# A change to a kernel

A Trainium2 kernel in Tile for eight cores. Each change is traced through the code before it is run; then its result is given, and at the end why.

## The inputs

From the reference program:

~~~python
kernel_name = 'mk_xattn_ffn_d1_seqx_r4_b990bf'
~~~

The reference program's inputs, by name, type and shape, before any split over the cores:

~~~text
x: bfloat16 [4, 512, 512]
ctx_2048: bfloat16 [4, 1024, 512]
L0_xattn_Wq: bfloat16 [512, 512]
L0_xattn_Wg: bfloat16 [512, 512]
L0_xattn_bg: bfloat16 [512]
L0_xattn_Wkv: bfloat16 [1024, 512]
L0_xattn_Wo: bfloat16 [512, 512]
L0_ffn_Wr: bfloat16 [512, 8]
L0_ffn_We: bfloat16 [8, 512, 512]
L0_ffn_be: bfloat16 [8, 512]
~~~

## The kernel

This version passes the check below.

~~~python
import contextlib
from concourse import bass, mybir
from concourse.libnrt import (
    PhysicalAddress,
    get_dma_mask_from_physical,
    logical_to_physical_core_id,
)
BF = mybir.dt.bfloat16
F32 = mybir.dt.float32
AF = mybir.ActivationFunctionType
ALU = mybir.AluOpType
WARM = 16
WARM2 = 6
EPS2_HI = 134.0 * 2.0**-26
def input_shard_spec():
    return {
        "x": (("core_a", "core_b"), "hbm", None),
        "ctx_2048": (("core_a", "core_b"), "hbm", None),
    }
def kernel(tc, ins, outs):
    ET = mybir.EngineType
    with tc.manual_schedule(engines={ET.PE, ET.Activation, ET.DVE, ET.SP, ET.Pool}):
        _body(tc, ins, outs)
def _body(tc, ins, outs):
    nc = tc.nc
    out = outs[0]
    x, ctx = ins["x"], ins["ctx_2048"]
    Wq, Wg, bg = ins["L0_xattn_Wq"], ins["L0_xattn_Wg"], ins["L0_xattn_bg"]
    Wkv, Wo = ins["L0_xattn_Wkv"], ins["L0_xattn_Wo"]
    Wr, We, be = ins["L0_ffn_Wr"], ins["L0_ffn_We"], ins["L0_ffn_be"]
    groups = [list(range(8))]
    with (
        tc.sbuf_pool(name="const", bufs=1) as cp,
        tc.sbuf_pool(name="work", bufs=2) as wp,
        tc.psum_pool(name="ps", bufs=4) as pp,
        contextlib.ExitStack() as es,
    ):
        def mm_tile(shape, name):
            return pp.tile(shape, F32, tag="mm", bufs=4, name=name)
        def tp_tile(shape, name, dt=BF):
            return pp.tile(shape, dt, tag="tp", bufs=2, name=name)
        wkT = cp.tile([128, 4, 512], BF, name="wkT")
        wvT = cp.tile([128, 4, 512], BF, name="wvT")
        wqT = cp.tile([128, 4, 512], BF, name="wqT")
        wgT = cp.tile([128, 4, 512], BF, name="wgT")
        xT = cp.tile([128, 4, 256], BF, name="xT")
        woT = cp.tile([128, 4, 512], BF, name="woT")
        ctxT = cp.tile([128, 4, 512], BF, name="ctxT")
        ctx_sb = cp.tile([128, 4, 512], BF, name="ctx_sb")
        x_sb = cp.tile([128, 2, 512], BF, name="x_sb")
        wo_sb = cp.tile([128, 4, 512], BF, name="wo_sb")
        we_sb = [cp.tile([128, 4, 512], BF, name=f"we_sb{e}") for e in range(8)]
        wr_sb = cp.tile([128, 4, 8], BF, name="wr_sb")
        be_sb = cp.tile([16, 512], BF, name="be_sb")
        bg4 = cp.tile([4, 128], BF, name="bg4")
        def rows(ap):
            return ap.rearrange("(j p) d -> p j d", p=128)
        def load_T(dst, src, r0, r1, d0=0):
            nc.sync.dma_start(out=dst[:, :, d0 : d0 + r1 - r0], in_=src[r0:r1, :], transpose=True)
        ctx_r = rows(ctx[0])
        nc.sync.dma_start(out=ctx_sb[:, 0, :], in_=ctx_r[:, 0, :])
        nc.scalar.dma_start(out=ctx_sb[:, 1, :], in_=ctx_r[:, 1, :])
        load_T(wkT, Wkv, 0, 256)
        load_T(wkT, Wkv, 256, 512, 256)
        load_T(wvT, Wkv, 512, 1024)
        load_T(xT, x[0], 0, 256)
        load_T(wqT, Wq, 0, 512)
        load_T(wgT, Wg, 0, 512)
        load_T(woT, Wo, 0, 512)
        nc.sync.dma_start(out=wo_sb[:], in_=rows(Wo))
        def load_expert(e, after=None):
            ld = nc.sync.dma_start(out=we_sb[e][:], in_=rows(We[e]))
            if after is not None:
                tc.add_manual_dep(
                    ld.ins, after.ins.name,
                    mybir.DependencyInfo(mybir.DependencyClass.Sync, mybir.DependencyReason.DATA),
                    reason="the exchange goes first on the DMA engines")
        ident = cp.tile([128, 128], BF, name="ident")
        ones = cp.tile([128, 128], BF, name="ones")
        mhalf = cp.tile([128, 1], F32, name="mhalf")
        nc.vector.memset(ones[:], 1.0)
        nc.vector.memset(mhalf[:], -0.5)
        nc.gpsimd.affine_select(
            out=ident[:], in_=ones[:], compare_op=ALU.is_equal, fill=0.0, base=0,
            pattern=[[-1, 128]], channel_multiplier=1,
        )
        nc.gpsimd.dma_start(out=ctx_sb[:, 2:4, :], in_=ctx_r[:, 2:4, :])
        bd = cp.tile([128, 4, 128], BF, name="bd")
        ksc = cp.tile([128, 64], BF, name="ksc")
        nc.vector.memset(ksc[:], 0.0)
        nc.vector.memset(bd[:], 0.0)
        eps_p = cp.tile([2, 32], BF, name="eps_p")
        nc.vector.memset(eps_p[:], 2e-6 - EPS2_HI)
        nc.vector.memset(eps_p[0:1, :], EPS2_HI)
        va = [cp.tile([128, 16, 33], BF, name=f"va{s}") for s in range(4)]
        for s in range(4):
            nc.gpsimd.memset(va[s][:, :, 32:33], 1.0)
        nmean_w = cp.tile([128, 128], BF, name="nmean_w")
        nc.vector.memset(nmean_w[:], -1.0 / 512.0)
        mean_w = cp.tile([128, 1], BF, name="mean_w")
        nc.vector.memset(mean_w[:], 1.0 / 512.0)
        wrx = cp.tile([128, 4, 18], BF, name="wrx")
        nc.vector.memset(wrx[:, :, 8:9], 1.0 / 512.0)
        nc.vector.memset(wrx[:, :, 17:18], 0.0)
        nc.gpsimd.memset(be_sb[:], 0.0)
        nc.sync.dma_start(out=be_sb[0:8, :], in_=be[:, :])
        nc.gpsimd.dma_start(out=x_sb[:, 0, :], in_=rows(x[0])[:, 0, :])
        hsel = cp.tile([16, 16, 32], BF, name="hsel")
        nc.gpsimd.tensor_copy(out=hsel[:], in_=ident[0:16, 0:16].unsqueeze(2).to_broadcast([16, 16, 32]))
        sel = cp.tile([16, 8, 128], BF, name="sel")
        nc.gpsimd.tensor_copy(out=sel[:], in_=ident[0:16, 8:16].unsqueeze(2).to_broadcast([16, 8, 128]))
        nc.gpsimd.dma_start(out=x_sb[:, 1, :], in_=rows(x[0])[:, 1, :])
        warm = mm_tile([128, 128], "warm")
        for _ in range(WARM):
            nc.tensor.matmul(warm[:], lhsT=ones[:], rhs=ones[:], start=True, stop=True)
        dve_pid = nc.vector.partition_id()
        def evac(eng, dst, src):
            if eng == "v":
                nc.vector.tensor_copy(out=dst, in_=src)
            else:
                nc.scalar.copy(out=dst, in_=src)
        def transpose_rows(src, dst, eng):
            ps = tp_tile([128, 4, 128], "tp_ps")
            for dt in range(4):
                nc.tensor.transpose(ps[:, dt, :], src[:, dt * 128 : dt * 128 + 128], ident[:])
            evac(eng, dst, ps[:])
        chunks = [(0, 0, 256), (0, 256, 256), (1, 0, 256), (1, 256, 128), (1, 384, 64), (1, 448, 64)]
        mark = cp.tile([128, 1], F32, name="mark")
        kva = cp.tile([128, 8, 132], BF, name="kva")
        allr = [cp.tile([128, 7, n], BF, name=f"allr{c}") for c, (t, f0, n) in enumerate(chunks)]
        kvpool = tc.psum_pool(name="kvpool", bufs=1)
        kp_ = kvpool.__enter__()
        kvps = kp_.tile([128, 4, 33], F32, name="kvps")
        def k_mm(s, kp=None, f0=0, n=512):
            kp = kp or mm_tile([128, 512], "kp")
            for dt in range(4):
                nc.tensor.matmul(
                    kp[:, f0 : f0 + n], lhsT=ctxT[:, dt, s * 128 : s * 128 + 128], rhs=wkT[:, dt, f0 : f0 + n],
                    start=dt == 0, stop=dt == 3)
            return kp
        def k_exp(kp):
            ek = wp.tile([128, 512], BF, name="ek")
            nc.scalar.activation(ek[:], kp[:], AF.Exp)
            return ek
        def k_ev(kp):
            return k_phi(kp, k_exp(kp))
        def k_phi(kp, ek):
            rk = wp.tile([128, 512], BF, name="rk")
            nc.vector.tensor_scalar(out=rk[:], in0=ek[:], scalar1=1.0, scalar2=None, op0=ALU.min)
            kf = wp.tile([128, 512], BF, name="kf", bufs=4)
            nc.vector.scalar_tensor_tensor(out=kf[:], in0=kp[:], scalar=0.0, in1=rk[:], op0=ALU.max, op1=ALU.add)
            return kf
        def v_tile(s):
            vp = mm_tile([128, 16, 32], "vp")
            for dt in range(4):
                nc.tensor.matmul(vp[:], lhsT=ctxT[:, dt, s * 128 : s * 128 + 128], rhs=wvT[:, dt, :], start=dt == 0, stop=dt == 3)
            nc.scalar.copy(out=va[s][:, :, 0:32], in_=vp[:])
        def kv_acc(s, kf):
            for g in range(4):
                for j in range(4):
                    h = 4 * g + j
                    nc.tensor.matmul(
                        kvps[32 * j : 32 * j + 32, g, :], lhsT=kf[:, h * 32 : h * 32 + 32], rhs=va[s][:, h, :],
                        start=(s == 0 and g == 0), stop=(s == 3), skip_group_check=True,
                    )
        mv = cp.tile([128, 2, 2], F32, name="mv")
        mr3 = cp.tile([128, 2, 3], BF, name="mr3")
        xcT = cp.tile([128, 4, 256], BF, name="xcT")
        xnT = cp.tile([128, 4, 256], BF, name="xnT")
        sums = cp.tile([128, 2], F32, name="sums")
        nmean = cp.tile([128, 1], F32, name="nmean")
        def mean_parts(t):
            nc.gpsimd.tensor_copy(out=mr3[:, t, 0:1], in_=mv[:, t, 0:1])
            nc.gpsimd.tensor_tensor(out=mr3[:, t, 1:2], in0=mv[:, t, 0:1], in1=mr3[:, t, 0:1], op=ALU.subtract)
        def rstd(t):
            with nc.allow_low_precision("rstd is a matmul operand"):
                nc.gpsimd.tensor_tensor(out=mr3[:, t, 2:3], in0=mv[:, t, 1:2], in1=mhalf[:], op=ALU.pow)
        def stats_dve(t):
            st = wp.tile([128, 6], F32, name="bn_st")
            nc.vector.bn_stats(out=st[:], in_=x_sb[:, t, :])
            nc.vector.bn_aggr(out=mv[:, t, :], in_=st[:])
            mean_parts(t)
            nc.gpsimd.tensor_scalar_add(mv[:, t, 1:2], mv[:, t, 1:2], 1e-5)
            rstd(t)
        def sum_act(t):
            junk = wp.tile([128, 512], BF, name="junk")
            nc.scalar.activation(junk[:], x_sb[:, t, :], AF.Identity, accum_out=sums[:, 0:1])
            nc.gpsimd.tensor_scalar(out=nmean[:], in0=sums[:, 0:1], scalar1=-1.0 / 512.0, scalar2=None, op0=ALU.mult)
            nc.gpsimd.tensor_scalar(out=mv[:, t, 0:1], in0=sums[:, 0:1], scalar1=1.0 / 512.0, scalar2=None, op0=ALU.mult)
            mean_parts(t)
        def var_act(t):
            junk = wp.tile([128, 512], BF, name="junk")
            nc.scalar.activation(junk[:], x_sb[:, t, :], AF.Square, bias=nmean[:], scale=1.0, accum_out=sums[:, 1:2])
            nc.gpsimd.tensor_scalar(
                out=mv[:, t, 1:2], in0=sums[:, 1:2], scalar1=1.0 / 512.0, scalar2=1e-5, op0=ALU.mult, op1=ALU.add)
            rstd(t)
        def spread_stats(t):
            sp = tp_tile([128, 2, 128], "sp", F32)
            for i in range(2):
                nc.tensor.matmul(sp[:, 0, :], lhsT=mr3[:, t, i : i + 1].to_broadcast([128, 128]), rhs=ident[:], start=i == 0, stop=i == 1)
            nc.tensor.matmul(sp[:, 1, :], lhsT=mr3[:, t, 2:3].to_broadcast([128, 128]), rhs=ident[:], start=True, stop=True)
            rb = wp.tile([128, 128], BF, name="rb")
            nc.scalar.copy(out=rb[:], in_=sp[:, 1, :])
            return sp, rb
        def normalize(t, sp_rb):
            sp, rb = sp_rb
            ts = slice(t * 128, t * 128 + 128)
            nc.vector.tensor_tensor(
                out=xcT[:, :, ts], in0=xT[:, :, ts], in1=sp[:, 0, :].unsqueeze(1).to_broadcast([128, 4, 128]), op=ALU.subtract)
            nc.vector.tensor_tensor(
                out=xnT[:, :, ts], in0=xcT[:, :, ts], in1=rb[:].unsqueeze(1).to_broadcast([128, 4, 128]), op=ALU.mult)
        transpose_rows(ctx_sb[:, 0, :], ctxT[:, :, 0:128], "v")
        transpose_rows(ctx_sb[:, 1, :], ctxT[:, :, 128:256], "a")
        kp0 = k_mm(0, None, 0, 256)
        transpose_rows(ctx_sb[:, 2, :], ctxT[:, :, 256:384], "v")
        kp1 = k_mm(1, None, 0, 256)
        transpose_rows(ctx_sb[:, 3, :], ctxT[:, :, 384:512], "a")
        stats_dve(0)
        kp2 = k_mm(2, None, 0, 256)
        k_mm(0, kp0, 256, 256)
        ek0 = k_exp(kp0)
        kf0 = k_phi(kp0, ek0)
        k_mm(1, kp1, 256, 256)
        ek1 = k_exp(kp1)
        kf1 = k_phi(kp1, ek1)
        sum_act(1)
        k_mm(2, kp2, 256, 256)
        ek2 = k_exp(kp2)
        kf2 = k_phi(kp2, ek2)
        var_act(1)
        nc.gpsimd.dma_start(out=bg4[:], in_=bg.rearrange("(g p) -> g p", p=128))
        nc.gpsimd.dma_start(out=wr_sb[:], in_=rows(Wr))
        kp3 = k_mm(3)
        ek3 = k_exp(kp3)
        n0 = spread_stats(0)
        normalize(0, n0)
        v_tile(0)
        kf3 = k_phi(kp3, ek3)
        v_tile(1)
        n1 = spread_stats(1)
        normalize(1, n1)
        v_tile(2)
        kv_acc(0, kf0)
        kv_acc(1, kf1)
        v_tile(3)
        kv_acc(2, kf2)
        qf = cp.tile([128, 4, 256], BF, name="qf")
        th = cp.tile([128, 4, 256], BF, name="th")
        def q_mm(g2, ggs, qp=None):
            qp = qp or mm_tile([128, 2, 256], "qp")
            for gg in ggs:
                g = g2 * 2 + gg
                for dt in range(4):
                    nc.tensor.matmul(qp[:, gg, :], lhsT=wqT[:, dt, g * 128 : g * 128 + 128], rhs=xnT[:, dt, :], start=dt == 0, stop=dt == 3)
            return qp
        def q_exp(qp):
            eq = wp.tile([128, 2, 256], BF, name="eq")
            nc.scalar.activation(eq[:], qp[:], AF.Exp)
            return eq
        def q_phi(g2, qp, eq):
            rq = wp.tile([128, 2, 256], BF, name="rq")
            nc.vector.tensor_scalar(out=rq[:], in0=eq[:], scalar1=1.0, scalar2=None, op0=ALU.min)
            nc.vector.scalar_tensor_tensor(out=qf[:, 2 * g2 : 2 * g2 + 2, :], in0=qp[:], scalar=0.0, in1=rq[:], op0=ALU.max, op1=ALU.add)
        def g_mm(g2, ggs, gp=None):
            gp = gp or mm_tile([128, 2, 256], "gp")
            for gg in ggs:
                for dt in range(4):
                    nc.tensor.matmul(
                        gp[:, gg, :], lhsT=wgT[:, dt, (g2 * 2 + gg) * 128 : (g2 * 2 + gg) * 128 + 128], rhs=xnT[:, dt, :],
                        start=dt == 0, stop=dt == 3)
            return gp
        def g_tanh(g, gp):
            nc.scalar.activation(th[:, g, :], gp[:, g % 2, :], AF.Tanh, bias=bgT[:, g : g + 1], scale=0.5)
        woc = cp.tile([128, 4, 512], BF, name="woc")
        def center(g, eng):
            if eng == "a":
                nc.scalar.activation(woc[:, g, :], woT[:, g, :], AF.Identity, bias=ncm[:, g, :], scale=1.0)
            else:
                e = nc.vector if eng == "v" else nc.gpsimd
                e.tensor_scalar(out=woc[:, g, :], in0=woT[:, g, :], scalar1=ws[:, g, 8:9], scalar2=None, op0=ALU.subtract)
        qp0 = q_mm(0, [0, 1])
        eq0 = q_exp(qp0)
        kv_acc(3, kf3)
        kvc = cp.tile([128, 4, 33], BF, name="kvc")
        nc.vector.tensor_copy(out=kvc[:], in_=kvps[:])
        kvpool.__exit__(None, None, None)
        cc = es.enter_context(tc.collective(
            replica_groups=groups, shared_outs=[kva[:]] + [a[:] for a in allr], sems=1 + len(chunks)))
        inc = cc.remote_dma_broadcast_einops(
            kva[:], kvc[:].rearrange("p g e -> p (g e)"), remote_sem=cc.sems[0], repeat="R p f -> S p R f")
        sent = nc.gpsimd.memset(mark[:], 0.0)
        cc.wait_inc(cc.sems[0], inc, acquire=[kva[:]])
        load_expert(0, sent)
        for e in range(1, 8):
            load_expert(e)
        qp1 = q_mm(1, [0, 1])
        eq1 = q_exp(qp1)
        bgT = cp.tile([128, 4], F32, name="bgT")
        bps = tp_tile([128, 4], "bps")
        nc.tensor.transpose(bps[:], bg4[:], ident[0:4, 0:4])
        nc.scalar.mul(bgT[:], bps[:], 0.5)
        cps = tp_tile([128, 8], "cps", F32)
        for dt in range(4):
            nc.tensor.matmul(cps[:], lhsT=nmean_w[:], rhs=wr_sb[:, dt, :], start=dt == 0, stop=dt == 3)
        wrc = wp.tile([128, 4, 8], F32, name="wrc")
        nc.vector.tensor_tensor(
            out=wrc[:], in0=wr_sb[:], in1=cps[:].unsqueeze(1).to_broadcast([128, 4, 8]), op=ALU.add)
        nc.vector.tensor_copy(out=wrx[:, :, 0:8], in_=wrc[:])
        nc.vector.tensor_tensor(out=wrx[:, :, 9:17], in0=wrc[:], in1=wrx[:, :, 0:8], op=ALU.subtract)
        q_phi(0, qp0, eq0)
        wms = tp_tile([128, 4, 18], "wms", F32)
        for g in range(4):
            for o in range(4):
                nc.tensor.matmul(
                    wms[:, g, :], lhsT=wo_sb[:, o, g * 128 : g * 128 + 128], rhs=wrx[:, o, :],
                    start=g == 0 and o == 0, stop=o == 3, skip_group_check=True)
        ws = cp.tile([128, 4, 9], F32, name="ws")
        wow = cp.tile([128, 4, 18], BF, name="wow")
        ncm = cp.tile([128, 4, 1], F32, name="ncm")
        nc.vector.tensor_reduce(
            out=ws[:], in_=wms[:].rearrange("p g (k c) -> p g c k", k=2), axis=mybir.AxisListType.X, op=ALU.add)
        nc.gpsimd.tensor_scalar(out=ncm[:], in0=ws[:, :, 8:9], scalar1=-1.0, scalar2=None, op0=ALU.mult)
        nc.gpsimd.tensor_copy(out=wow[:, :, 0:9], in_=ws[:])
        nc.gpsimd.tensor_tensor(out=wow[:, :, 9:18], in0=ws[:], in1=wow[:, :, 0:9], op=ALU.subtract)
        center(0, "p")
        center(1, "a")
        gp0 = g_mm(0, [0, 1])
        g_tanh(0, gp0)
        g_tanh(1, gp0)
        gp1 = g_mm(1, [0])
        q_phi(1, qp1, eq1)
        center(3, "p")
        kvs = cp.tile([128, 4, 33], BF, name="kvs")
        pair = (dve_pid // 2) * 2
        nc.vector.tensor_tensor(
            out=kvs[:].rearrange("p g e -> p (g e)"), in0=kva[:, bass.ds(pair, 1), :].rearrange("p o f -> p (o f)"),
            in1=kva[:, bass.ds(pair + 1, 1), :].rearrange("p o f -> p (o f)"), op=ALU.add)
        for j in range(4):
            p = slice(32 * j, 32 * j + 32)
            nc.vector.tensor_scalar(
                out=ksc[p, j : j + 61 : 20], in0=kvs[p, :, 32:33].rearrange("p g o -> p (g o)"),
                scalar1=2.0, scalar2=None, op0=ALU.mult)
        for j in range(4):
            p = slice(32 * j, 32 * j + 32)
            evac("v", bd[p, :, 32 * j : 32 * j + 32], kvs[p, :, 0:32])
        oppool = tc.psum_pool(name="oppool", bufs=1)
        op_ = oppool.__enter__()
        ops = [op_.tile([128, 512], F32, name=f"op{t}") for t in range(2)]
        agT = cp.tile([128, 4, 256], BF, name="agT")
        def recip_z():
            dn = tp_tile([128, 2, 16], "dn", F32)
            nc.tensor.matmul(
                dn[:].rearrange("p t h -> p (t h)"), lhsT=ones[0:2, :], rhs=eps_p[:], start=True, stop=False, skip_group_check=True)
            for t in range(2):
                for g in range(4):
                    nc.tensor.matmul(
                        dn[:, t, :], lhsT=qf[:, g, t * 128 : t * 128 + 128], rhs=ksc[:, g * 16 : g * 16 + 16],
                        start=False, stop=g == 3, skip_group_check=True)
            zr = wp.tile([128, 2, 16], BF, name="zr")
            with nc.allow_low_precision("z is a matmul operand"):
                nc.vector.reciprocal(out=zr[:], in_=dn[:])
            return zr
        def transpose_z(zr):
            zps = tp_tile([16, 2, 128], "zps")
            for t in range(2):
                nc.tensor.transpose(zps[:, t, :], zr[:, t, :], ident[:])
            zT = wp.tile([16, 256], BF, name="zT")
            nc.scalar.copy(out=zT[:], in_=zps[:].rearrange("h t s -> h (t s)"))
            return zT
        def att_num(h):
            num = mm_tile([128, 2, 256], "num")
            for gg in range(2):
                nc.tensor.matmul(num[:, gg, :], lhsT=bd[:, 2 * h + gg, :], rhs=qf[:, 2 * h + gg, :], start=True, stop=True)
            return num
        def att_gate(h, num):
            tg = wp.tile([128, 2, 256], F32, name="tg")
            nc.vector.scalar_tensor_tensor(
                out=tg[:], in0=th[:, 2 * h : 2 * h + 2, :], scalar=1.0, in1=num[:], op0=ALU.add, op1=ALU.mult)
            return tg
        def att_zb(h, zT):
            zb = mm_tile([128, 2, 256], "zb")
            for gg in range(2):
                g = 2 * h + gg
                nc.tensor.matmul(
                    zb[:, gg, :], lhsT=hsel[:, 4 * g : 4 * g + 4, :].rearrange("k h e -> k (h e)"), rhs=zT[:], start=True, stop=True)
            return zb
        def att_z(h, tg, zb):
            nc.vector.tensor_tensor(out=agT[:, 2 * h : 2 * h + 2, :], in0=tg[:], in1=zb[:], op=ALU.mult)
        x2ps = [op[:].rearrange("p (o s) -> p o s", s=128) for op in ops]
        x2Ts, lgs, rss, lgps, sqs = {}, {}, {}, {}, {}
        def lg_x(t):
            lgps[t] = tp_tile([128, 18], "lg", F32)
            for dt in range(4):
                nc.tensor.matmul(
                    lgps[t][:], lhsT=xT[:, dt, t * 128 : t * 128 + 128], rhs=wrx[:, dt, :], start=dt == 0, stop=False)
        def lg_a(t):
            for g in range(4):
                nc.tensor.matmul(lgps[t][:], lhsT=agT[:, g, t * 128 : t * 128 + 128], rhs=wow[:, g, :], start=False, stop=g == 3)
        def o_proj(t, h):
            for o in range(4):
                for g in (2 * h, 2 * h + 1):
                    nc.tensor.matmul(
                        x2ps[t][:, o, :], lhsT=woc[:, g, o * 128 : o * 128 + 128], rhs=agT[:, g, t * 128 : t * 128 + 128],
                        start=g == 0 and o == 0, stop=g == 3, skip_group_check=True)
        def add_x(t):
            x2T = wp.tile([128, 4, 128], BF, name="x2T")
            nc.vector.tensor_tensor(out=x2T[:], in0=x2ps[t], in1=xcT[:, :, t * 128 : t * 128 + 128], op=ALU.add)
            x2Ts[t] = x2T
        def square(t):
            sq = wp.tile([128, 4, 128], BF, name="sq")
            nc.scalar.activation(sq[:], x2Ts[t][:], AF.Square)
            sqs[t] = sq
        def var(t):
            vps = tp_tile([128, 1], "vps", F32)
            for o in range(4):
                nc.tensor.matmul(vps[:], lhsT=sqs[t][:, o, :], rhs=mean_w[:], start=o == 0, stop=o == 3)
            ve = wp.tile([128, 1], F32, name="bn_ve")
            nc.vector.tensor_scalar_add(ve[:], vps[:], 1e-5)
            rs = wp.tile([128, 1], F32, name="bn_rs")
            nc.gpsimd.tensor_tensor(out=rs[:], in0=ve[:], in1=mhalf[:], op=ALU.pow)
            rss[t] = rs
        def residual(t):
            for o in range(4):
                nc.tensor.matmul(
                    ops[t][:, o * 128 : o * 128 + 128], lhsT=x2Ts[t][:, o, :], rhs=ident[:],
                    start=o == 0, stop=False, skip_group_check=True)
        zr = recip_z()
        num0 = att_num(0)
        tg0 = att_gate(0, num0)
        zT = transpose_z(zr)
        g_mm(1, [1], gp1)
        g_tanh(2, gp1)
        g_tanh(3, gp1)
        center(2, "a")
        zb0 = att_zb(0, zT)
        att_z(0, tg0, zb0)
        num1 = att_num(1)
        tg1 = att_gate(1, num1)
        zb1 = att_zb(1, zT)
        lg_x(0)
        lg_x(1)
        o_proj(0, 0)
        o_proj(1, 0)
        att_z(1, tg1, zb1)
        gts, gbs = {}, {}
        def router(t):
            lg = wp.tile([128, 9], F32, name="lgs")
            nc.vector.tensor_reduce(
                out=lg[:], in_=lgps[t][:].rearrange("p (k c) -> p c k", k=2), axis=mybir.AxisListType.X, op=ALU.add)
            lgs[t] = lg
            lg = lgs[t][:, 0:8]
            m8 = wp.tile([128, 8], F32, name="m8")
            nc.vector.max(out=m8[:], in_=lg)
            lc = wp.tile([128, 8], F32, name="lc")
            nc.vector.tensor_scalar(out=lc[:], in0=lg, scalar1=m8[:, 0:1], scalar2=None, op0=ALU.subtract)
            yield
            nc.vector.memset(m8[:, 2:8], 3.0e38)
            mr = wp.tile([128, 8], F32, name="mr")
            nc.vector.match_replace(out=mr[:], in_to_replace=m8[:], in_values=lg, imm_value=-3.0e38)
            yield
            rs = rss[t]
            ex = wp.tile([128, 8], F32, name="ex")
            nc.scalar.activation(ex[:], lc[:], AF.Exp, scale=rs[:])
            yield
            ge = wp.tile([128, 8], F32, name="ge")
            sm = wp.tile([128, 1], F32, name="sm")
            nc.vector.scalar_tensor_tensor(out=ge[:], in0=mr[:], scalar=-2.9e38, in1=ex[:], op0=ALU.is_lt, op1=ALU.mult, accum_out=sm[:])
            rsm = wp.tile([128, 1], F32, name="rsm")
            nc.vector.reciprocal(out=rsm[:], in_=sm[:])
            g16 = wp.tile([128, 16], BF, name="g16")
            gt = wp.tile([128, 8], F32, name="gt")
            nc.vector.tensor_scalar(out=g16[:, 0:8], in0=ge[:], scalar1=rsm[:], scalar2=None, op0=ALU.mult)
            nc.vector.tensor_scalar(out=g16[:, 8:16], in0=ge[:], scalar1=rsm[:], scalar2=rs[:], op0=ALU.mult, op1=ALU.mult)
            if t == 0:
                nc.vector.tensor_scalar(out=gt[:], in0=ge[:], scalar1=rsm[:], scalar2=rs[:], op0=ALU.mult, op1=ALU.mult)
            gts[t], gbs[t] = gt, g16
            yield
        def gates_tr(t):
            gtp = tp_tile([16, 128], "gtp")
            nc.tensor.transpose(gtp[:], gbs[t][:], ident[:])
            gT = wp.tile([16, 128], BF, name="gT")
            nc.scalar.copy(out=gT[:], in_=gtp[:])
            gTs[t] = gT
        def bias_acc(t):
            nc.tensor.matmul(ops[t][:], lhsT=gTs[t][:], rhs=be_sb[:], start=False, stop=False, skip_group_check=True)
        gTs, gbcs, gxs = {}, [cp.tile([128, 8, 128], BF, name=f"gbc{t}") for t in range(2)], {}
        g_dram = nc.dram_tensor([8, 128], BF)
        def spread(t, h):
            gp = tp_tile([128, 4, 128], "gbp", F32)
            for e in range(4):
                nc.tensor.matmul(gp[:, e, :], lhsT=sel[:, 4 * h + e, :], rhs=gTs[t][:], start=True, stop=True)
            nc.scalar.copy(out=gbcs[t][:, 4 * h : 4 * h + 4, :], in_=gp[:])
        def scale_in(t, e):
            gx = wp.tile([128, 4, 128], BF, name="gx", bufs=12)
            nc.vector.tensor_tensor(
                out=gx[:], in0=x2Ts[t][:], in1=gbcs[t][:, e, :].unsqueeze(1).to_broadcast([128, 4, 128]), op=ALU.mult)
            gxs[t, e] = gx
        def acc_mm(t, e, f0=0, n=512):
            for dt in range(4):
                nc.tensor.matmul(
                    ops[t][:, f0 : f0 + n], lhsT=gxs[t, e][:, dt, :], rhs=we_sb[e][:, dt, f0 : f0 + n],
                    start=False, stop=(e == 7 and dt == 3), skip_group_check=True)
        res = [cp.tile([128, n], BF, name=f"res{c}") for c, (t, f0, n) in enumerate(chunks)]
        chain = []
        def exp_mm(e, between=None):
            ep = mm_tile([128, 512], "ep")
            for dt in range(4):
                if dt == 3 and between is not None:
                    between()
                nc.tensor.matmul(ep[:], lhsT=x2Ts[0][:, dt, :], rhs=we_sb[e][:, dt, :], start=dt == 0, stop=dt == 3)
            return ep
        def exp_evac(e, ep):
            acc = wp.tile([128, 512], F32, name="acc", bufs=3)
            if e == 0:
                nc.vector.tensor_scalar(out=acc[:], in0=ep[:], scalar1=gts[0][:, 0:1], scalar2=None, op0=ALU.mult)
            else:
                nc.vector.scalar_tensor_tensor(
                    out=acc[:], in0=ep[:], scalar=gts[0][:, e : e + 1], in1=chain[-1][:], op0=ALU.mult, op1=ALU.add)
            chain.append(acc)
        o_proj(0, 1)
        add_x(0)
        lg_a(0)
        r0, r1 = router(0), router(1)
        next(r0)
        next(r0)
        square(0)
        o_proj(1, 1)
        add_x(1)
        lg_a(1)
        square(1)
        ep0 = exp_mm(0, lambda: var(0))
        residual(0)
        next(r1)
        next(r1)
        next(r0)
        ep1 = exp_mm(1)
        residual(1)
        var(1)
        next(r0)
        next(r1)
        ep2 = exp_mm(2)
        gates_tr(0)
        next(r1)
        exp_evac(0, ep0)
        bias_acc(0)
        spread(0, 1)
        exp_evac(1, ep1)
        gates_tr(1)
        nc.scalar.dma_start(out=g_dram[:, :], in_=gTs[1][8:16, :])
        nc.scalar.dma_start(out=gbcs[1][:], in_=g_dram[:, :].unsqueeze(0).to_broadcast([128, 8, 128]))
        ep3 = exp_mm(3)
        scale_in(0, 4)
        scale_in(0, 5)
        bias_acc(1)
        scale_in(0, 6)
        scale_in(0, 7)
        exp_evac(2, ep2)
        acc_mm(0, 4)
        acc1 = wp.tile([128, 256], F32, name="acc1")
        nc.scalar.activation(acc1[:], ops[1][:, 256:512], AF.Identity, bias=lgs[1][:, 8:9], scale=1.0)
        exp_evac(3, ep3)
        acc_mm(0, 5)
        acc_mm(0, 6)
        acc_mm(0, 7)
        for e in range(4):
            scale_in(1, e)
        for c in range(2):
            f = slice(256 * c, 256 * c + 256)
            nc.vector.scalar_tensor_tensor(
                out=res[c][:], in0=ops[0][:, f], scalar=lgs[0][:, 8:9], in1=chain[-1][:, f], op0=ALU.add, op1=ALU.add)
        for e in range(4, 8):
            scale_in(1, e)
        for e in range(8):
            acc_mm(1, e, 0, 256)
        nc.vector.tensor_scalar(out=res[2][:], in0=ops[1][:, 0:256], scalar1=lgs[1][:, 8:9], scalar2=None, op0=ALU.add)
        for c in range(3, len(chunks)):
            _, f0, n = chunks[c]
            ep = mm_tile([128, n], "epl")
            for e in range(8):
                for dt in range(4):
                    nc.tensor.matmul(
                        ep[:], lhsT=gxs[1, e][:, dt, :], rhs=we_sb[e][:, dt, f0 : f0 + n],
                        start=(e == 0 and dt == 0), stop=(e == 7 and dt == 3))
            nc.vector.tensor_tensor(out=res[c][:], in0=ep[:], in1=acc1[:, f0 - 256 : f0 - 256 + n], op=ALU.add)
        for arm in tc.SwitchCoreId([mybir.EngineType.Pool], n=512):
            rank = arm.logical % 8
            root = logical_to_physical_core_id(arm.logical - rank, arm.node_id_4, trn_type="TRN2")
            pa = PhysicalAddress.from_phys(root, node_id=arm.node_id_4)
            if rank:
                mask = get_dma_mask_from_physical(arm.pa.phys, root)
                for c in range(len(chunks)):
                    cc.remote_dma(allr[c][:, rank - 1, :], res[c][:], remote_sem=cc.sems[1 + c],
                                  pid=pa.pnc, routing_id=pa.rid, dma_engine_mask=mask)
            else:
                cc.wait_entry_barrier(synchronizes=[a[:] for a in allr])
                masks = [
                    get_dma_mask_from_physical(
                        logical_to_physical_core_id(arm.logical + r, arm.node_id_4, trn_type="TRN2"), root)
                    for r in range(1, 8)
                ]
                tot = sum(bin(m).count("1") for m in masks)
                for c in range(len(chunks)):
                    cc.wait_inc(cc.sems[1 + c], tot, acquire=[allr[c][:]])
        es.close()
        o_r = out.rearrange("b (h t p) f -> p (b h) t f", h=2, t=2, p=128)
        pid = nc.partition_id()
        with tc.If(pid == 0):
            for c, (t, f0, n) in enumerate(chunks):
                nc.sync.dma_start(out=o_r[:, 0, t, f0 : f0 + n], in_=res[c][:])
                nc.sync.dma_start(out=o_r[:, 1:8, t, f0 : f0 + n], in_=allr[c][:])
        oppool.__exit__(None, None, None)
~~~

## The check

Each version is built for the chip and then run in the instruction-level simulator with its race detector on. The run must end, and the outputs must be finite and agree with the reference within bounds. A version can fail by a data race, a semaphore race, a deadlock, NaN or inf, wrong values, a read of memory that it has not written, or a refusal by the build. The simulator fills memory that was never written with NaN and refuses most reads of bytes that still belong to an earlier tile. Tile gives a tile its slot at its first write; tiles of one tag take their slots in the order in which the code first writes them, while other ready work may be reordered; a deadlock over slots is found when the kernel is built.

## Change 1, to the kernel above

~~~diff
--- before.py
+++ after.py
@@ -223,13 +223,14 @@
         k_mm(1, kp1, 256, 256)
         ek1 = k_exp(kp1)
         kf1 = k_phi(kp1, ek1)
+        nc.gpsimd.dma_start(out=wr_sb[:], in_=rows(Wr))
         sum_act(1)
         k_mm(2, kp2, 256, 256)
         ek2 = k_exp(kp2)
         kf2 = k_phi(kp2, ek2)
         var_act(1)
         nc.gpsimd.dma_start(out=bg4[:], in_=bg.rearrange("(g p) -> g p", p=128))
-        nc.gpsimd.dma_start(out=wr_sb[:], in_=rows(Wr))
+        nc.gpsimd.remote_dma_hostgen_rebase()
         kp3 = k_mm(3)
         ek3 = k_exp(kp3)
         n0 = spread_stats(0)
@@ -242,6 +243,14 @@
         v_tile(2)
         kv_acc(0, kf0)
         kv_acc(1, kf1)
+        cps = tp_tile([128, 8], "cps", F32)
+        for dt in range(4):
+            nc.tensor.matmul(cps[:], lhsT=nmean_w[:], rhs=wr_sb[:, dt, :], start=dt == 0, stop=dt == 3)
+        wrc = wp.tile([128, 4, 8], F32, name="wrc")
+        nc.vector.tensor_tensor(
+            out=wrc[:], in0=wr_sb[:], in1=cps[:].unsqueeze(1).to_broadcast([128, 4, 8]), op=ALU.add)
+        nc.vector.tensor_copy(out=wrx[:, :, 0:8], in_=wrc[:])
+        nc.vector.tensor_tensor(out=wrx[:, :, 9:17], in0=wrc[:], in1=wrx[:, :, 0:8], op=ALU.subtract)
         v_tile(3)
         kv_acc(2, kf2)
         qf = cp.tile([128, 4, 256], BF, name="qf")
@@ -299,15 +308,6 @@
         bps = tp_tile([128, 4], "bps")
         nc.tensor.transpose(bps[:], bg4[:], ident[0:4, 0:4])
         nc.scalar.mul(bgT[:], bps[:], 0.5)
-        cps = tp_tile([128, 8], "cps", F32)
-        for dt in range(4):
-            nc.tensor.matmul(cps[:], lhsT=nmean_w[:], rhs=wr_sb[:, dt, :], start=dt == 0, stop=dt == 3)
-        wrc = wp.tile([128, 4, 8], F32, name="wrc")
-        nc.vector.tensor_tensor(
-            out=wrc[:], in0=wr_sb[:], in1=cps[:].unsqueeze(1).to_broadcast([128, 4, 8]), op=ALU.add)
-        nc.vector.tensor_copy(out=wrx[:, :, 0:8], in_=wrc[:])
-        nc.vector.tensor_tensor(out=wrx[:, :, 9:17], in0=wrc[:], in1=wrx[:, :, 0:8], op=ALU.subtract)
-        q_phi(0, qp0, eq0)
         wms = tp_tile([128, 4, 18], "wms", F32)
         for g in range(4):
             for o in range(4):
~~~

### Trace

1. The diff, hunk by hunk.
 - Hunk 1: the Pool-queue load of `wr_sb` moves up, ahead of `sum_act(1)`. Its old line, after the `bg4` load, becomes `nc.gpsimd.remote_dma_hostgen_rebase()`, with no operands.
 - Hunk 2: the `cps` matmuls (tag `tp`, bufs 2), `wrc` and the two writes of `wrx` are added after `kv_acc(1, kf1)` and before `v_tile(3)`.
 - Hunk 3: nine lines go after `nc.scalar.mul(bgT[:], bps[:], 0.5)`: the eight lines of the `cps`/`wrc`/`wrx` block, and `q_phi(0, qp0, eq0)`.

2. `wr_sb` load. Is the tile ready for its new first reader? The writer is `nc.gpsimd.dma_start(out=wr_sb[:], in_=rows(Wr))`, and the readers are the four `cps` matmuls and the `wrc` add. All of them still follow the write in program order, so Tile tracks the read-after-write and emits the wait. Nothing else writes `wr_sb`. Closed.

3. `remote_dma_hostgen_rebase()`. It stands on the Pool queue between the `bg4` load and the later Pool work. It names no tile, and its body is not printed; the Trainium skill does not say what it does. No fault can be drawn from the printed lines.

4. `cps` in its new place: slots of `tp`. First writes around it run: four `tp_ps`, then `sp` of t=0, `sp` of t=1, `cps`, then `bps`, `wms`. With two slots, `cps` takes the slot of `sp` 0. The readers of that tile are the `rb` copy on ScalarE and the subtract of `normalize(0)` on VectorE. Both are written before `cps` and depend on nothing after it. `bps` waits for `sp` 1, read by `normalize(1)`, also earlier. `wms` waits for `cps`, whose reader is the `wrc` add. No cycle among the slots.

5. `cps` operands. `nmean_w` and `wrx` columns 8 and 17 are set by memsets near the start. The `wrc` add has one PSUM input and one SBUF input, within the one-PSUM-input limit the Trainium skill gives on its PSUM page. `wrx[:, :, 0:8]` is written before the 9:17 subtract reads it, and Tile orders the pair on VectorE. `wms` and `lg_x` read `wrx` later. The moved block is whole: eight lines out, eight lines in. Closed.

6. `q_phi(0, qp0, eq0)`. Is it re-added elsewhere? Hunk 2 adds eight lines, all `cps`/`wrc`/`wrx`; hunk 1 adds the load and the rebase. The header offsets agree: old 299 becomes new 308, which is +1 from hunk 1 and +8 from hunk 2. So nothing was inserted between hunks, and the call is simply gone. What did it write? `nc.vector.scalar_tensor_tensor(out=qf[:, 2 * g2 : 2 * g2 + 2, :], ...)` with g2 = 0 writes `qf[:, 0:2, :]`.

7. Does another line write those bytes? `qf` is `cp.tile([128, 4, 256], BF, name="qf")`. Its only writer is `q_phi`, and the remaining call is `q_phi(1, qp1, eq1)`, which writes `qf[:, 2:4, :]`. No memset touches `qf`. So half of it, 2 x 256 x 2 = 1024 bytes per partition, is never written.

8. Who reads it? `recip_z` runs `nc.tensor.matmul(dn[:, t, :], lhsT=qf[:, g, ...], rhs=ksc[...])` for t = 0, 1 and g = 0 to 3. The first trip, t=0 g=0, reads `qf[:, 0, 0:128]`; g=1 reads the other missing block; g=2 and g=3 read written data. `att_num(0)` also reads `qf[:, 0, :]` and `qf[:, 1, :]` as rhs. Zeros in `ksc` or `bd` would not mask a NaN operand, since NaN times zero is NaN. Every core runs these lines, and no branch skips them.

9. Side effects of the removal on slots. `qp0` now has `q_exp` as its last reader, so its `mm` slot frees earlier; `eq0` has a writer and no reader, and its slot frees after the write. Neither can block a later tile. `rq` is first written by `q_phi(1)`. No deadlock follows.

10. Weighing. The relocated router block and the earlier load hold; the rebase call cannot be settled but shows no fault. The certain fault on every schedule is the read of `qf[:, 0:2, :]`, met first at the `dn` matmul with g=0. Those bytes belong to a one-buffer tile that no instruction fills, so they hold the NaN fill, which would then run through `zr`, `agT` and the outputs. The forecast is failure by a read of memory never written, with NaN as its visible consequence.

Verdict before the run: it reads memory that it has not written, or goes out of bounds (chance of passing: 3 in 100).

### Result

The version read memory that it had not written, or went out of bounds.

~~~text
concourse.bass_interp.WorkerFailure: Worker process crashed during simulation: 1 (exit code 1), 2 (exit code 1), 3 (exit code 1), 4 (exit code 1), 5 (exit code 1), 6 (exit code 1), 7 (exit code 1), 8 (exit code 1)
Worker 1 raised RuntimeError: Attempt to read data for sbuf tensor qf_407 (id: 74) accessed memory that's uninitialized
(The other workers' errors are in this exception's `raised`, and on stderr.)
~~~

## Trying a fix

Steps 6 to 8 found this fault: `q_phi(0, qp0, eq0)` left with hunk 3 and never returned. The message's `qf_407` is `qf`, whose `qf[:, 0:2, :]` lost its only writer; "uninitialized" is the read step 8 places first in `recip_z`. The repair restores that call.

~~~diff
--- before.py
+++ after.py
@@ -309,4 +309,5 @@
         nc.tensor.transpose(bps[:], bg4[:], ident[0:4, 0:4])
         nc.scalar.mul(bgT[:], bps[:], 0.5)
+        q_phi(0, qp0, eq0)
         wms = tp_tile([128, 4, 18], "wms", F32)
         for g in range(4):
~~~

With the call back after the `bgT` scaling, both halves of `qf` are written before `recip_z` and `att_num(0)`. `qp0` and `eq0` are live there, since the restored call reads them, and both tags have room. No bytes are added. The router block stays early and its slots close. The remaining risk is `remote_dma_hostgen_rebase()`, which built, but whose effect on the later sends is not shown by the printed lines. Chance of passing: 91 in 100.

The patched version passed the check.

The patched version passed, so the call was the only thing the check lacked; it was not run on a chip. The patch cures the fault and gives up no part of the change. The rebase call and the moved block passed only together. The message names no reading instruction, so "is the read step 8 places first" is a likely reading, not a shown one.

## Why change 1 failed

The deciding rule comes from the check: a version can fail by a read of memory that it has not written. Before the change, `q_phi(0, qp0, eq0)` stood before `recip_z` and `att_num(0)` in the code, and Tile made those readers wait for its write.

A chip would be harmed too by the code's own arithmetic: the denominators and the attention of the first two groups would be formed from whatever SBUF held (not run).

The trace in hindsight. Steps 6 to 8 decided it. Their recount holds: 2 x 256 x 2 = 1024 bytes per partition, and the header offsets +1 and +8 take 299 to 308.

Step 10 is false in "which would then run through `zr`, `agT` and the outputs" and in "with NaN as its visible consequence": the simulator refused the read itself, so nothing ran on and no NaN was seen.

Step 3 rested on a body not printed. The failed run shows that the build accepted the rebase call. The patched version keeps it, and also the moved router block of steps 4 and 5, so neither is a fault under this check.

To carry over. When a block of lines is moved, match every removed line with its reappearance; for a call that does not reappear, list which slice of which tile it alone wrote and who reads that slice.
